# A change to a kernel

A Trainium2 kernel in Tile. Each change is traced through the code before it is run; then its result is given, and at the end why.

## The inputs

From the reference program:

~~~python
kernel_name = 'mk_flamingo_gated_d2_seqx_r4_b9f3e1'
~~~

The reference program's inputs, by name, type and shape:

~~~text
x: float32 [32, 112, 256]
ctx_512: float32 [32, 375, 128]
g_xattn: float32 [2]
g_ffn: float32 [2]
L0_xattn_Wq: float32 [256, 256]
L0_xattn_bq: float32 [256]
L0_xattn_Wk: float32 [128, 256]
L0_xattn_bk: float32 [256]
L0_xattn_Wv: float32 [128, 256]
L0_xattn_bv: float32 [256]
L0_xattn_Wo: float32 [256, 256]
L0_xattn_bo: float32 [256]
L0_ffn_wf: float32 [256, 256]
L0_ffn_uf: float32 [256, 256]
L0_ffn_bf: float32 [256]
L0_ffn_wi: float32 [256, 256]
L0_ffn_ui: float32 [256, 256]
L0_ffn_bi: float32 [256]
L0_ffn_wc: float32 [256, 256]
L0_ffn_uc: float32 [256, 256]
L0_ffn_bc: float32 [256]
L0_ffn_wo: float32 [256, 256]
L0_ffn_uo: float32 [256, 256]
L0_ffn_bo: float32 [256]
L0_ffn_in_c: float32 [256]
L1_xattn_Wq: float32 [256, 1024]
L1_xattn_Wk: float32 [128, 1024]
L1_xattn_Wv: float32 [128, 1024]
L1_xattn_Wo: float32 [1024, 256]
L1_xattn_bo: float32 [256]
L1_ffn_centroids: float32 [64, 256]
L1_ffn_expert_biases: float32 [64]
L1_ffn_Ws_up: float32 [256, 128]
L1_ffn_Ws_down: float32 [128, 256]
L1_ffn_W_up: float32 [64, 256, 128]
L1_ffn_W_down: float32 [64, 128, 256]
~~~

## The kernel

This version passes the check below. Parts that the changes do not touch are left out, as marked.

~~~python
from collections import deque
from contextlib import ExitStack
import concourse.bass as bass
import concourse.tile as tile
from concourse import mybir
from concourse._compat import with_exitstack
from concourse.masks import make_identity
F32 = mybir.dt.float32
F32R = mybir.dt.float32r
BF = mybir.dt.bfloat16
I32 = mybir.dt.int32
AF = mybir.ActivationFunctionType
ALU = mybir.AluOpType
AX = mybir.AxisListType
ET = mybir.EngineType
PSUM = bass.MemoryType.PSUM
DRAM = bass.MemoryType.DRAM
B, S, D = 32, 112, 256
LKV, LKP, DC = 375, 376, 128
NH = 16
KC, NKC = 125, 3
G = 4
NG = B // G
GT = G * S
INNER = 1024
E, F, TOPK = 64, 128, 8
EPS = 1e-5
MAGIC = 0x5F3759DF
REPLACED = -3.0e38
XR, C_W, C_POS, C_TOK = 276, 256, 264, 272
RS = B * S + 128
NT = (B * S * TOPK - E) // 128 + E
NONE = float(1 << 20)
WHY = "built on the chip from counts of at most 3584 rows"
C_BQ, C_BK, C_BV, C_INC, C_BG = 0, 2, 4, 6, 8
R_BO0, R_BOF, R_BO1, R_EB, R_G = 0, 256, 512, 768, 832
NROW = 836
@with_exitstack
def flamingo_kernel(ctx: ExitStack, tc: tile.TileContext, a: dict, out: bass.AP):
    nc = tc.nc
    const = ctx.enter_context(tc.tile_pool(name="const", bufs=1))
    small = ctx.enter_context(tc.tile_pool(name="small", bufs=4))
    dram = ctx.enter_context(tc.tile_pool(name="dram", bufs=1, space=DRAM))
    ident = const.tile([128, 128], F32, tag="ident", name="ident")
    make_identity(nc, ident)
    cols = const.tile([128, 14], F32, tag="cols", name="cols")
    nc.sync.dma_start(cols, a["cols"])
    rows = const.tile([S, NROW], F32, tag="rows", name="rows")
    nc.sync.dma_start(rows, a["rows"].partition_broadcast(S))
    tg = const.tile([S, 4], F32, tag="tg", name="tg")
    nc.scalar.activation(tg, rows[:, R_G : R_G + 4], AF.Tanh)
    xd = dram.tile([B, S, D], F32, tag="xd", name="xd")
    x2d = dram.tile([B, S, D], F32, tag="x2d", name="x2d")
    def layer0():
        with ExitStack() as l0:
            stp = l0.enter_context(tc.tile_pool(name="stp", bufs=1))
            stats = stp.tile([S, B, 2], F32, tag="stats", name="stats")
            eps = stp.tile([S, 1], F32, tag="eps", name="eps")
            nc.gpsimd.memset(eps, EPS)
            xs = [stp.tile([S, G, D], F32, tag=f"x{g}", name=f"x{g}") for g in range(NG)]
            work = l0.enter_context(tc.tile_pool(name="work", bufs=2))
            def row_stats(b):
                st = small.tile([S, 6], F32, tag="bn", name=f"bn_{b}")
                nc.vector.bn_stats(st, xs[b // G][:, b % G, :])
                nc.vector.bn_aggr(stats[:, b, :], st)
            def inverse_std(tag):
                sd = small.tile([S, B], F32, tag="sd", name=f"sd_{tag}", bufs=1)
                nc.scalar.activation(sd, stats[:, :, 1], AF.Sqrt, bias=eps)
                rstd = small.tile([S, B], F32, tag="rstd", name=f"rstd_{tag}", bufs=2)
                nc.vector.reciprocal(rstd, sd)
                return rstd
            def normed_T(g, rstd, dst, psum, tag):
                xn = work.tile([S, G, D], F32, tag="xn", name=f"xn_{tag}_{g}")
# ... lines 74 to 79 left out
                for c in range(2):
                    pt = psum.tile([128, GT], F32, tag="mm", name=f"ptx_{tag}_{g}_{c}")
# ... lines 82 to 86 left out
            def add_gated(b, branch, gate):
                xb = xs[b // G][:, b % G, :]
                nc.vector.scalar_tensor_tensor(xb, branch, tg[:, gate : gate + 1], xb, ALU.mult, ALU.add)
                row_stats(b)
            def softmax_group(pools, tag, score):
                p = pools["p"].tile([S, G, LKV], F32, tag="p", name=f"p_{tag}")
                nmax = small.tile([S, 4], F32, tag="nmax", name=f"nmax_{tag}")
                tot = small.tile([S, 4], F32, tag="tot", name=f"tot_{tag}")
                for h in range(2):
                    ps = pools["ps_s"].tile([S, 2, 512], F32, tag="s", name=f"ps_{tag}_{h}")
# ... lines 97 to 107 left out
                inv = small.tile([S, 4], F32, tag="inv", name=f"inv_{tag}")
# ... lines 109 to 112 left out
            def transposed_group(pools, tag, p, n):
                pT = pools["p"].tile([KC, NKC, 4 * S], F32, tag="pT", name=f"pT_{tag}")
                for kc in range(NKC):
                    pt = pools["ps_t"].tile([KC, 4 * S], F32, tag="t", name=f"pt_{tag}_{kc}")
# ... lines 117 to 125 left out
            def output_rows(pools, tag, b, oT, w, nchunk, bias, gate):
                po = pools["ps_m"].tile([S, D], F32, tag="mm", name=f"po_{tag}_{b}")
                for c in range(nchunk):
                    nc.tensor.matmul(
                        po, oT[:, c, :], w[:, c, :], start=(c == 0), stop=(c == nchunk - 1)
                    )
                t = work.tile([S, D], F32, tag="t", name=f"to_{tag}_{b}")
                nc.vector.tensor_tensor(t, po, rows[:, bias : bias + D], ALU.add)
                add_gated(b, t, gate)
            def run_attention(first, second):
                held = None
                for b in range(B):
                    for g in range(4):
                        p = first(b, g)
                        if held is not None:
                            second(*held)
                        held = (b, g, p)
                second(*held)
            with ExitStack() as att:
                cpool = att.enter_context(tc.tile_pool(name="ctxT", bufs=1))
                cts = [cpool.tile([DC, G, LKV], F32, tag=f"c{g}", name=f"c{g}") for g in range(NG)]
                with ExitStack() as ph:
                    wp = ph.enter_context(tc.tile_pool(name="w0", bufs=1))
                    wq = wp.tile([128, 2, D], F32, tag="wq", name="wq0")
                    wk = wp.tile([DC, D], F32, tag="wk", name="wk0")
                    wv = wp.tile([DC, 2 * D], F32, tag="wv", name="wv0")
                    wo = wp.tile([128, 2, D], F32, tag="wo", name="wo0")
# ... lines 153 to 164 left out
                    par = wp.tile([128, 2], F32, tag="par", name="par")
# ... lines 166 to 169 left out
                    pools = {
                        "p": ph.enter_context(tc.tile_pool(name="p0", bufs=2)),
                        "kv": ph.enter_context(tc.tile_pool(name="kv0", bufs=2)),
                        "ps_s": ph.enter_context(tc.tile_pool(name="ps_s0", bufs=2, space=PSUM)),
                        "ps_t": ph.enter_context(tc.tile_pool(name="ps_t0", bufs=2, space=PSUM)),
                        "ps_m": ph.enter_context(tc.tile_pool(name="ps_m0", bufs=2, space=PSUM)),
# ... lines 176 to 181 left out
                    def queries0(g):
                        xT = kvp.tile([128, 2, GT], F32, tag="xT", name=f"xTa_{g}", bufs=1)
                        normed_T(g, rstd, xT, ps_m, "a0")
                        qm = kvp.tile([128, 2, 2, GT], F32, tag="qm", name=f"qm_{g}")
                        for c in range(2):
                            pq = ps_m.tile([128, GT], F32, tag="mm", name=f"pq0_{g}_{c}")
# ... lines 188 to 198 left out
                    def keys0(b):
                        ct = cts[b // G][:, b % G, :]
                        kT = kvp.tile([128, 2, LKV], F32, tag="kT", name=f"kT0_{b}")
                        for c in range(2):
                            pk = ps_m.tile([128, LKV], F32, tag="mm", name=f"pk0_{b}_{c}")
# ... lines 204 to 209 left out
                        v = kvp.tile([KC, NKC, 2 * D], F32, tag="v", name=f"v0_{b}")
                        for kc in range(NKC):
                            pv = ps_m.tile([KC, 2 * D], F32, tag="mm", name=f"pv0_{b}_{kc}")
# ... lines 213 to 216 left out
                        oT = kvp.tile([128, 2, S], F32, tag="oT", name=f"oT0_{b}")
# ... lines 218 to 224 left out
                        def score(j, dst):
                            h = 4 * g + j
                            c, r0 = h // 8, 32 * (h // 2 % 4)
                            nc.tensor.matmul(
                                dst, qm[r0 : r0 + 32, c, h % 2, j0 : j0 + S], kT[r0 : r0 + 32, c, :],
                                start=True, stop=True,
                            )
                        return softmax_group(pools, f"a0_{b}_{g}", score)
                    def second0(b, g, p):
                        _, v, oT = live[b]
                        pT = transposed_group(pools, f"a0_{b}_{g}", p, g)
                        po = ps_m.tile([128, S], F32, tag="mm", name=f"pav0_{b}_{g}")
# ... lines 237 to 256 left out
                with ExitStack() as ph:
                    wp = ph.enter_context(tc.tile_pool(name="wr", bufs=1))
                    wg = wp.tile([128, 2, 3 * D], F32, tag="wg", name="wg")
                    ug = wp.tile([128, 2, 3 * D], F32, tag="ug", name="ug")
                    wot = wp.tile([128, 2, D], F32, tag="wot", name="wot")
                    uot = wp.tile([128, 2, D], F32, tag="uot", name="uot")
                    for dst, name in ((wg, "wg"), (ug, "ug"), (wot, "wot"), (uot, "uot")):
                        nc.sync.dma_start(dst, a[name].rearrange("(c p) m -> p c m", p=128))
                    rp = ph.enter_context(tc.tile_pool(name="r", bufs=2))
                    ps_g = ph.enter_context(tc.tile_pool(name="ps_g", bufs=2, space=PSUM))
                    ps_m = ph.enter_context(tc.tile_pool(name="ps_mr", bufs=2, space=PSUM))
                    rstd = inverse_std("r")
                    xTs = []
                    def norm_r(g):
                        xT = wp.tile([128, 2, GT], F32, tag=f"xT{g}", name=f"xTr_{g}")
                        normed_T(g, rstd, xT, ps_m, "r")
                        xTs.append(xT)
                    def from_x(t):
                        ps = []
                        for q in range(3):
                            pg = ps_g.tile([128, 2, S], F32, tag=f"g{q}", name=f"pg{q}_{t}")
# ... lines 278 to 286 left out
                    cT = rp.tile([128, 2, S], F32, tag="c", name="c_init")
# ... lines 288 to 292 left out
                    for t in range(B):
# ... lines 294 to 296 left out
                        for q in range(3):
# ... lines 298 to 304 left out
                            gt = rp.tile([128, 2, S], F32, tag=f"gate{q}", name=f"gate{q}_{t}")
# ... lines 306 to 316 left out
                        cT = rp.tile([128, 2, S], F32, tag="c", name=f"c_{t}")
                        nc.vector.tensor_tensor(cT, tanh_g, sig_f, ALU.add)
                    pc = ps_m.tile([S, D], F32, tag="mm", name="pc")
                    for k in range(2):
                        nc.tensor.matmul(pc, cT[:, k, :], uot[:, k, :], start=(k == 0), stop=(k == 1))
                    cterm = rp.tile([S, D], F32, tag="cterm", name="cterm", bufs=1)
                    nc.vector.tensor_tensor(cterm, pc, rows[:, R_BOF : R_BOF + D], ALU.add)
                    for t in range(B):
                        po = ps_m.tile([S, D], F32, tag="mm", name=f"ph_{t}")
# ... lines 326 to 330 left out
                        h = work.tile([S, D], F32, tag="t", name=f"h_{t}")
# ... lines 332 to 336 left out
    def inverse_std(var, n, tag):
        v = small.tile([S, n], F32, tag="rs_v", name=f"rs_v_{tag}")
        y = small.tile([S, n], F32, tag="rs_y", name=f"rs_y_{tag}")
        t = small.tile([S, n], F32, tag="rs_t", name=f"rs_t_{tag}")
        nc.vector.tensor_scalar(v, var, EPS, None, ALU.add)
        nc.vector.tensor_scalar(t.bitcast(I32), v.bitcast(I32), 1, None, ALU.logical_shift_right)
        nc.vector.tensor_scalar(y.bitcast(I32), t.bitcast(I32), -1, MAGIC, ALU.mult, ALU.add)
        for _ in range(4):
            nc.vector.tensor_tensor(t, y, y, ALU.mult)
            nc.vector.scalar_tensor_tensor(t, t, -0.5, v, ALU.mult, ALU.mult)
            nc.vector.scalar_tensor_tensor(y, t, 1.5, y, ALU.add, ALU.mult)
        return y
    def row_stats(x4, tag):
        mv = small.tile([S, G, 2], F32, tag="mv", name=f"mv_{tag}")
        for j in range(G):
            st = small.tile([S, 6], F32, tag="bn", name=f"bn_{tag}_{j}")
            nc.vector.bn_stats(st, x4[:, j, :])
            nc.vector.bn_aggr(mv[:, j, :], st)
            yield
        rstd = inverse_std(mv[:, :, 1], G, tag)
        yield
        return mv, rstd
    def iota(t, pattern, up=0):
        nc.gpsimd.iota(t, pattern=pattern, base=0, channel_multiplier=up,
                       allow_small_or_imprecise_dtypes=True)
    cent = const.tile([128, 2, E], F32, tag="cent", name="cent")
    nc.sync.dma_start(cent, a["centT"].rearrange("(c p) e -> p c e", p=128))
    line = const.tile([128, 128], F32, tag="line", name="line")
    iota(line, [[1, 128]])
    part = const.tile([128, 1], F32, tag="part", name="part")
    iota(part, [[0, 1]], 1)
    before = const.tile([S, S], BF, tag="before", name="before")
    nc.vector.tensor_scalar(before, line[:S, :S], part[:S], None, ALU.is_gt)
    ones = const.tile([128, 128], F32, tag="ones", name="ones")
    nc.vector.memset(ones, 1.0)
    onesb = const.tile([S, S], BF, tag="onesb", name="onesb")
    nc.vector.memset(onesb, 1.0)
    tok0 = const.tile([S, G], F32, tag="tok0", name="tok0")
    iota(tok0, [[S * TOPK, G]], TOPK)
    first_row = const.tile([1, E], F32, tag="first_row", name="first_row")
    iota(first_row, [[RS, E]])
    xbuf = dram.tile([E * RS + 128, XR], F32, tag="xbuf", name="xbuf")
    ybuf = dram.tile([B * S * TOPK, D], F32, tag="ybuf", name="ybuf")
    xTd = dram.tile([NG, 128, 2, GT], F32, tag="xTd", name="xTd")
    pad = const.tile([128, XR], F32, tag="pad", name="pad")
# ... lines 382 to 385 left out
    def scatter(group, *args, **kw):
        ins = nc.gpsimd.indirect_dma_start(*args, **kw).ins
        tc.declare_no_dep(ins, group=group, reason="each row is written once")
        tc.add_to_no_dep_group(group, ins)
    def route(g, x4, pool, psum):
        mv, rstd = yield from row_stats(x4, f"e{g}")
        row = pool.tile([S, G, XR], F32, tag="row", name=f"row_{g}")
# ... lines 393 to 399 left out
        xT = pool.tile([128, 2, GT], F32, tag="xTe", name=f"xTe_{g}")
# ... lines 401 to 416 left out
        biased = pool.tile([S, G, E], F32, tag="biased", name=f"biased_{g}")
        rest = pool.tile([S, G, E], F32, tag="rest", name=f"rest_{g}")
        aff = pool.tile([S, G, E], F32, tag="aff", name=f"aff_{g}")
        mask = pool.tile([S, G, E], BF, tag="mask", name=f"mask_{g}")
# ... lines 421 to 425 left out
        for j in range(G):
            top = small.tile([S, TOPK], F32, tag="top", name=f"top_{g}_{j}")
# ... lines 428 to 438 left out
        nc.tensor.matmul(pr, before, mask, start=False, stop=False, **kw)
# ... lines 440 to 445 left out
        slot = pool.tile([S, G, E], F32, tag="rest", name=f"slot_{g}")
# ... lines 447 to 452 left out
        routing["next"] = small.tile([1, E], F32, tag="next", name=f"next_{g}")
# ... lines 454 to 457 left out
        w = pool.tile([S, G, TOPK], F32, tag="w", name=f"w_{g}")
        for j in range(G):
            for k in range(TOPK):
                junk = small.tile([S, E], F32, tag="junk", name=f"junk_{g}_{j}_{k}", bufs=2)
# ... lines 462 to 470 left out
        tot = small.tile([S, G], F32, tag="wtot", name=f"wtot_{g}")
# ... lines 472 to 478 left out
        pos = pool.tile([S, G, TOPK], I32, tag="pos", name=f"pos_{g}")
# ... lines 480 to 489 left out
    def split(hi, lo, src, scale=None):
        if scale is None:
            nc.scalar.copy(hi, src)
            nc.vector.tensor_tensor(lo, src, hi.bitcast(F32), ALU.subtract)
        else:
            nc.scalar.activation(hi, src, AF.Copy, scale=scale)
            nc.vector.scalar_tensor_tensor(lo, src, scale, hi.bitcast(F32), ALU.mult, ALU.subtract)
    qkd = [dram.tile([4, 128, 2, G, DC], F32, tag=f"qkd{i}", name=f"qkd{i}") for i in range(2)]
    def fold_weights(pool, wvo):
        with ExitStack() as ph:
            wp = ph.enter_context(tc.tile_pool(name="w1", bufs=1))
            ps = ph.enter_context(tc.tile_pool(name="ps_f", bufs=3, space=PSUM))
            wt = {}
            for name, n in (("wq1T", D), ("wk1T", DC), ("wv1T", DC), ("wo1", D)):
                wt[name] = wp.tile([128, 8, n], F32, tag=name, name=name)
                nc.sync.dma_start(wt[name], a[name].rearrange("(c p) m -> p c m", p=128))
            for hg in range(4):
                qk = [wp.tile([128, 2, G, DC], F32R, tag=f"qk{i}", name=f"qk{i}_{hg}", bufs=2) for i in range(2)]
                for odd in range(2):
                    pa = ps.tile([128, 2, 2, DC], F32, tag="f", name=f"pqk_{hg}_{odd}")
# ... lines 510 to 520 left out
            for h4 in range(4):
                for odd in range(2):
                    pa = ps.tile([128, 2, D], F32, tag="f", name=f"pvo_{h4}_{odd}")
# ... lines 524 to 526 left out
                            pa[:, j, :], wt["wv1T"][r, 2 * h4 + j, :], wt["wo1"][r, 2 * h4 + j, :],
                            start=True, stop=True,
                        )
                    hs = slice(4 * h4 + odd, 4 * h4 + 4, 2)
                    split(wvo[0][:, hs], wvo[1][:, hs], pa)
    def attention1():
        with ExitStack() as ph:
            wp = ph.enter_context(tc.tile_pool(name="wvo", bufs=1))
            wvo = [wp.tile([128, NH, D], F32R, tag=f"wvo{i}", name=f"wvo{i}") for i in range(2)]
            gbo = wp.tile([S, D], F32, tag="gbo", name="gbo")
            nc.vector.tensor_scalar(gbo, rows[:, R_BO1 : R_BO1 + D], tg[:, 1:2], None, ALU.mult)
            fold_weights(wp, wvo)
            pool = ph.enter_context(tc.tile_pool(name="a1", bufs=2))
            rpool = ph.enter_context(tc.tile_pool(name="route", bufs=1))
            ps_s = ph.enter_context(tc.tile_pool(name="ps_s", bufs=3, space=PSUM))
            ps_t = ph.enter_context(tc.tile_pool(name="ps_t", bufs=2, space=PSUM))
            ps_m = ph.enter_context(tc.tile_pool(name="ps_m", bufs=1, space=PSUM))
            ps_o = ph.enter_context(tc.tile_pool(name="ps_o", bufs=1, space=PSUM))
            def psum_t(shape, name):
                return ps_t.tile(shape, F32, tag="t", name=name)
            fill = deque()
            def step(n=1):
                for _ in range(n):
                    while fill:
                        try:
                            next(fill[0])
                            break
                        except StopIteration:
                            fill.popleft()
            xgs, xTs, cts, qks, qs = {}, {}, {}, {}, {}
            def context(b):
                raw = pool.tile([DC, LKP], F32, tag="rawT", name=f"rawT_{b}")
                nc.sync.dma_start(raw, a["ctxT"][:, b, :])
                rawn = pool.tile([KC, NKC, DC], F32, tag="rawN", name=f"rawN_{b}")
                nc.sync.dma_start(rawn, a["ctx"][b].rearrange("(c p) d -> p c d", p=KC))
                cT = [pool.tile([DC, LKP], F32R, tag=f"cT{i}", name=f"cT{i}_{b}", bufs=6) for i in range(2)]
                cN = [pool.tile([KC, NKC, DC], F32R, tag=f"cN{i}", name=f"cN{i}_{b}", bufs=6) for i in range(2)]
                for t, r in ((cT, raw), (cN, rawn)):
                    nc.gpsimd.tensor_copy(t[0], r)
                    nc.gpsimd.tensor_tensor(t[1], r, t[0].bitcast(F32), ALU.subtract)
                cts[b] = (cT, cN)
            def load_x(g):
                xgs[g] = pool.tile([S, G, D], F32, tag="xg", name=f"xg_{g}")
                nc.sync.dma_start(xgs[g], xd[g * G : (g + 1) * G].rearrange("b s d -> s b d"))
            def prepare(g):
                x4 = xgs[g]
                mv, rstd = yield from row_stats(x4, f"a{g}")
                xn = pool.tile([S, G, D], F32, tag="xn", name=f"xn_{g}", bufs=1)
                for j in range(G):
                    nc.vector.tensor_scalar(
                        xn[:, j, :], x4[:, j, :], mv[:, j, 0:1], rstd[:, j : j + 1],
                        ALU.subtract, ALU.mult,
                    )
                    yield
                nc.gpsimd.tensor_tensor(
                    x4, x4, gbo.unsqueeze(1).to_broadcast([S, G, D]), ALU.add
                )
                xT = [pool.tile([128, 2, GT], F32R, tag=f"xT{i}", name=f"xT{i}_{g}") for i in range(2)]
                for c in range(2):
                    pt = psum_t([128, GT], f"ptn_{g}_{c}")
                    for j in range(G):
                        nc.tensor.transpose(
                            pt[:, j * S : (j + 1) * S], xn[:, j, c * 128 : (c + 1) * 128],
                            ident[:S, :S],
                        )
                    split(xT[0][:, c, :], xT[1][:, c, :], pt)
                    yield
                xTs[g] = xT
            def load_qk(k):
                qks[k] = [pool.tile([128, 2, G, DC], F32R, tag=f"qk{i}", name=f"qk{i}_{k}") for i in range(2)]
                for i in range(2):
                    nc.sync.dma_start(qks[k][i].bitcast(F32), qkd[i][k % 4])
            def queries(k, j):
                w, xT = qks[k], xTs[k // 4]
                pq = ps_m.tile([128, GT], F32, tag="m", name=f"pq_{k}_{j}")
                n = 0
                for u, v in ((0, 0), (0, 1), (1, 0)):
                    for c in range(2):
                        nc.tensor.matmul(
                            pq, w[u][:, c, j, :], xT[v][:, c, :], start=(n == 0), stop=(n == 5)
                        )
                        n += 1
                q = [pool.tile([128, GT], F32R, tag=f"q{i}", name=f"q{i}_{k}_{j}", bufs=7) for i in range(2)]
                split(q[0], q[1], pq)
                qs[k, j] = q
            po = {}
            class Item:
                def __init__(self, n):
                    self.n, self.k, self.b4 = n, n // 4, n % 4
                    self.g, self.hg = n // 16, n // 4 % 4
                    self.b = self.g * G + self.b4
                    self.p = pool.tile([S, G, LKP], F32, tag="p", name=f"p_{n}")
                    self.nmax = small.tile([S, 4], F32, tag="nmax", name=f"nmax_{n}")
                    self.tot = small.tile([S, 4], F32, tag="tot", name=f"tot_{n}")
                    self.inv = small.tile([S, 4], F32, tag="inv", name=f"inv_{n}")
                    self.pT = {}
                def scores(self, j):
                    cT, q = cts[self.b][0], qs[self.k, j]
                    ps = ps_s.tile([S, LKP], F32, tag="s", name=f"ps_{self.n}_{j}")
                    t = slice(self.b4 * S, (self.b4 + 1) * S)
                    for i, (u, v) in enumerate(((0, 0), (0, 1), (1, 0))):
                        nc.tensor.matmul(ps, q[u][:, t], cT[v], start=(i == 0), stop=(i == 2))
                    nc.vector.tensor_reduce(
                        self.nmax[:, j : j + 1], ps[:, :LKV], AX.X, ALU.max, negate=True
                    )
                    nc.scalar.activation(
                        self.p[:, j, :LKV], ps[:, :LKV], AF.Exp,
                        bias=self.nmax[:, j : j + 1], accum_out=self.tot[:, j : j + 1],
                    )
                def normalise(self, j0):
                    js = slice(j0, j0 + 2)
                    nc.vector.reciprocal(self.inv[:, js], self.tot[:, js])
                    nc.vector.tensor_scalar(
                        self.p[:, j0, :LKV], self.p[:, j0, :LKV], self.inv[:, j0 : j0 + 1],
                        None, ALU.mult,
                    )
                    j1 = j0 + 1
                    nc.scalar.activation(
                        self.p[:, j1, :LKV], self.p[:, j1, :LKV], AF.Copy,
                        scale=self.inv[:, j1 : j1 + 1],
                    )
                def transpose(self, kc):
                    pt = psum_t([KC, GT], f"pt_{self.n}_{kc}")
                    for j in range(4):
                        nc.tensor.transpose(
                            pt[:, j * S : (j + 1) * S], self.p[:, j, kc * KC : (kc + 1) * KC],
                            ident[:S, :S],
                        )
                    pT = [pool.tile([KC, GT], F32R, tag=f"pT{i}", name=f"pT{i}_{self.n}_{kc}", bufs=4) for i in range(2)]
                    split(pT[0], pT[1], pt)
                    self.pT[kc] = pT
                def attend(self, kc):
                    if kc == 0:
                        self.pu = ps_m.tile([128, GT], F32, tag="m", name=f"pu_{self.n}")
                    cN, pT = cts[self.b][1], self.pT[kc]
                    for i, (u, v) in enumerate(((0, 0), (1, 0), (0, 1))):
                        nc.tensor.matmul(
                            self.pu, cN[u][:, kc, :], pT[v],
                            start=(kc == 0 and i == 0), stop=(kc == 2 and i == 2),
                        )
                    if kc == 2:
                        self.u = [pool.tile([128, GT], F32R, tag=f"u{i}", name=f"u{i}_{self.n}") for i in range(2)]
                        split(self.u[0], self.u[1], self.pu)
                def output(self):
                    if self.hg == 0 and self.b4 % 2 == 0:
                        po[self.b4 // 2] = ps_o.tile(
                            [S, 2, D], F32, tag=f"o{self.b4 // 2}", name=f"po_{self.n}"
                        )
                    o = po[self.b4 // 2][:, self.b4 % 2, :]
                    for i, (u, v) in enumerate(((0, 0), (0, 1), (1, 0))):
                        for j in range(4):
                            nc.tensor.matmul(
                                o, self.u[u][:, j * S : (j + 1) * S], wvo[v][:, 4 * self.hg + j, :],
                                start=(self.hg == 0 and self.b4 % 2 == 0 and i == 0 and j == 0),
                                stop=(self.hg == 3 and self.b4 % 2 == 1 and i == 2 and j == 3),
                                skip_group_check=True,
                            )
                    if self.hg == 3:
                        xb = xgs[self.g][:, self.b4, :]
                        nc.vector.scalar_tensor_tensor(xb, o, tg[:, 1:2], xb, ALU.mult, ALU.add)
                        if self.b4 == 3:
                            nc.sync.dma_start(
                                x2d[self.g * G : (self.g + 1) * G].rearrange("b s d -> s b d"),
                                xgs[self.g],
                            )
                            fill.append(route(self.g, xgs[self.g], rpool, psum_t))
            load_x(0)
            for b in range(5):
                context(b)
            load_qk(0)
            for _ in prepare(0):
                pass
            for j in range(4):
                queries(0, j)
            items = {0: Item(0)}
            for j in range(4):
                items[0].scores(j)
            items[0].normalise(0)
            items[0].normalise(2)
            N = 16 * NG
            for n in range(N):
                it, prev = items[n], items.pop(n - 1, None)
                nx = items[n + 1] = Item(n + 1) if n + 1 < N else None
                g, hg, b4, k = it.g, it.hg, it.b4, it.k
                if b4 == 0 and k + 1 < 4 * NG:
                    load_qk(k + 1)
                if hg == 1 and b4 == 0 and g + 1 < NG:
                    load_x(g + 1)
                if hg == 2 and b4 == 0 and g + 1 < NG:
                    fill.appendleft(prepare(g + 1))
                if n % 16 >= 12 and it.b + 5 < B:
                    context(it.b + 5)
                if nx:
                    nx.scores(0)
                    nx.scores(1)
                if prev:
                    prev.output()
                step(2)
                it.transpose(0)
                it.transpose(1)
                if nx:
                    nx.normalise(0)
                it.attend(0)
                if nx:
                    nx.scores(2)
                step(1)
                it.transpose(2)
                it.attend(1)
                if k + 1 < 4 * NG and b4 < 3:
                    queries(k + 1, b4)
                    if b4 == 2:
                        queries(k + 1, 3)
                if nx:
                    nx.scores(3)
                step(1)
                it.attend(2)
                if nx:
                    nx.normalise(2)
            items[N - 1].output()
            while fill:
                step()
    def experts():
        with ExitStack() as ph:
            wp = ph.enter_context(tc.tile_pool(name="we", bufs=1))
            w = wp.tile([128, E, 512], F32, tag="w", name="w")
            for i in range(4):
                nc.scalar.dma_start(w[:, i * 16 : (i + 1) * 16], a["w"][:, i * 16 : (i + 1) * 16])
            wflat = w.rearrange("p e f -> p (e f)")
            xs = wp.tile([S, B, D], F32, tag="xs", name="xs")
            nc.sync.dma_start(xs, x2d.rearrange("b s d -> s b d"))
            su = wp.tile([128, 2, F], F32, tag="su", name="su")
            nc.sync.dma_start(su, a["ws_up"].rearrange("(c p) f -> p c f", p=128))
            sdn = wp.tile([F, D], F32, tag="sdn", name="sdn")
            nc.sync.dma_start(sdn, a["ws_down"])
            slot1 = wp.tile([128, NT], F32, tag="slot1", name="slot1")
            rowi = wp.tile([1, NT], I32, tag="rowi", name="rowi")
            wcol = wp.tile([1, NT], I32, tag="wcol", name="wcol")
            k8 = wp.tile([128, TOPK], F32, tag="k8", name="k8")
            iota(k8, [[1, TOPK]])
            with ExitStack() as p2:
                tp = p2.enter_context(tc.tile_pool(name="tiles", bufs=1))
                pl = p2.enter_context(tc.tile_pool(name="pl", bufs=1, space=PSUM))
                nxt = routing["next"]
                nxi = tp.tile([1, E], I32, tag="nxi", name="nxi")
                nc.vector.tensor_copy(nxi, nxt)
                for e in range(E):
                    r = nc.values_load(
                        nxi[:1, e : e + 1], engines=(ET.SP,), min_val=0, max_val=E * RS - 128,
                        skip_runtime_bounds_check_because=WHY,
                    )
                    nc.sync.dma_start(xbuf[bass.ds(r, 128), :], pad)
                cnt = tp.tile([1, E], F32, tag="cnt", name="cnt")
                nc.vector.tensor_tensor(cnt, nxt, first_row, ALU.subtract)
                pcc = pl.tile([E, 1], F32, tag="pcc", name="pcc")
                nc.tensor.matmul(pcc, cnt, ones[:1, :1], start=True, stop=True)
                full = tp.tile([E, B * S // 128], F32, tag="full", name="full")
                iota(full, [[128, B * S // 128]])
                cc = tp.tile([E, 1], F32, tag="cc", name="cc")
                nc.vector.tensor_copy(cc, pcc)
                nt = tp.tile([E, 1], F32, tag="nt", name="nt")
                nc.vector.tensor_scalar(full, full, cc, 0.0, ALU.is_lt, ALU.add, accum_out=nt)
                upto = tp.tile([E, E], F32, tag="upto", name="upto")
                nc.vector.tensor_scalar(upto, line[:E, :E], part[:E], None, ALU.is_ge)
                pe = pl.tile([E, 1], F32, tag="pe", name="pe")
                nc.tensor.matmul(pe, upto, nt, start=True, stop=True)
                end = tp.tile([E, 1], F32, tag="end", name="end")
                nc.vector.tensor_copy(end, pe)
                ti = tp.tile([128, NT], F32, tag="ti", name="ti")
                iota(ti, [[1, NT]])
                past = tp.tile([E, NT], F32, tag="past", name="past")
                nc.vector.tensor_scalar(past, ti[:E], end, None, ALU.is_ge)
                ntb = tp.tile([E, 128], F32, tag="ntb", name="ntb")
                nc.vector.tensor_scalar(ntb, ones[:E], nt, None, ALU.mult)
                pex = pl.tile([128, NT], F32, tag="pex", name="pex")
                nc.tensor.matmul(pex, ones[:E], past, start=True, stop=True)
                pst = pl.tile([128, NT], F32, tag="pst", name="pst")
                nc.tensor.matmul(pst, ntb, past, start=True, stop=True)
                nc.vector.tensor_tensor(ti, ti, pst, ALU.subtract)
                nc.vector.tensor_scalar(ti, ti, 128.0, None, ALU.mult)
                nc.vector.scalar_tensor_tensor(ti, pex, float(RS), ti, ALU.mult, ALU.add)
                nc.vector.tensor_scalar(ti, ti, float(E * RS), None, ALU.min)
                nc.vector.tensor_copy(rowi, ti[:1])
                nc.vector.tensor_scalar(slot1, ti, part, 1.0, ALU.add, ALU.add)
                nc.vector.tensor_scalar(past[:1], pex[:1], float(E - 1), 512.0, ALU.min, ALU.mult)
                nc.vector.tensor_copy(wcol, past[:1])
            ps_t = ph.enter_context(tc.tile_pool(name="ps_te", bufs=2, space=PSUM))
            ps_u = ph.enter_context(tc.tile_pool(name="ps_u", bufs=2, space=PSUM))
            ps_y = ph.enter_context(tc.tile_pool(name="ps_y", bufs=2, space=PSUM))
            def shared(g, pool):
                xT = pool.tile([128, 2, GT], F32, tag="xTs", name=f"xTs_{g}")
                nc.sync.dma_start(xT, xTd[g])
                pu = ps_u.tile([F, GT], F32, tag="u", name=f"pus_{g}")
                for k in range(2):
                    nc.tensor.matmul(pu, su[:, k, :], xT[:, k, :], start=(k == 0), stop=(k == 1))
                h = pool.tile([F, GT], F32, tag="hs", name=f"hs_{g}")
                nc.scalar.activation(h, pu, AF.Silu)
                for j in range(G):
                    py = ps_y.tile([S, D], F32, tag="y", name=f"pys_{g}_{j}")
                    nc.tensor.matmul(py, h[:, j * S : (j + 1) * S], sdn, start=True, stop=True)
                    xb = xs[:, g * G + j, :]
                    nc.vector.scalar_tensor_tensor(xb, py, tg[:, 3:4], xb, ALU.mult, ALU.add)
            with tc.tile_pool(name="sh", bufs=2) as pool:
                for g in range(NG):
                    shared(g, pool)
            def load(i, pool):
                r = nc.values_load(
                    rowi[:1, i : i + 1], engines=(ET.SP,), min_val=0, max_val=E * RS,
                    skip_runtime_bounds_check_because=WHY,
                )
                xr = pool.tile([128, XR], F32, tag="xr", name=f"xr_{i}", bufs=5)
                nc.sync.dma_start(xr, xbuf[bass.ds(r, 128), :])
                return xr
            def column(i, engine):
                return nc.values_load(
                    wcol[:1, i : i + 1], engines=(engine,), min_val=0, max_val=(E - 1) * 512,
                    skip_runtime_bounds_check_because=WHY,
                )
            def up(i, xr, pool):
                wu = pool.tile([128, 2, F], F32, tag="wu", name=f"wu_{i}")
                nc.scalar.copy(
                    wu.rearrange("p c f -> p (c f)"),
                    wflat[:, bass.ds(column(i, ET.Activation), 2 * F)],
                )
                pt = ps_t.tile([128, 2, 128], F32, tag="t", name=f"pte_{i}")
                for c in range(2):
                    nc.tensor.transpose(pt[:, c, :], xr[:, c * 128 : (c + 1) * 128], ident)
                xT = pool.tile([128, 2, 128], F32, tag="xT", name=f"xT_{i}")
                nc.vector.tensor_copy(xT, pt)
                pu = ps_u.tile([F, 128], F32, tag="u", name=f"pu_{i}")
                for c in range(2):
                    nc.tensor.matmul(pu, wu[:, c, :], xT[:, c, :], start=(c == 0), stop=(c == 1))
                h = pool.tile([F, 128], F32, tag="h", name=f"h_{i}")
                nc.scalar.activation(h, pu, AF.Silu)
                wd = pool.tile([128, 2], F32, tag="wd", name=f"wd_{i}")
                junk = pool.tile([128, 2, TOPK], F32, tag="junk", name=f"junk_{i}")
                for m, src in enumerate((xr[:, C_W : C_W + TOPK], k8)):
                    nc.vector.scalar_tensor_tensor(
                        junk[:, m], xr[:, C_POS : C_POS + TOPK], slot1[:, i : i + 1], src,
                        ALU.is_equal, ALU.mult, accum_out=wd[:, m : m + 1],
                    )
                to = pool.tile([128, 1], I32, tag="to", name=f"to_{i}", bufs=6)
                nc.vector.tensor_scalar(to, wd[:, 1:2], xr[:, C_TOK : C_TOK + 1], None, ALU.add)
                return h, wd, to
            def down(i, h, wd, to, pool):
                py = ps_y.tile([128, D], F32, tag="y", name=f"py_{i}")
                nc.tensor.matmul(
                    py, h, wflat[:, bass.ds(column(i, ET.PE) + 2 * F, D)], start=True, stop=True
                )
                y = pool.tile([128, D], F32, tag="y", name=f"y_{i}", bufs=6)
                nc.scalar.activation(y, py, AF.Copy, scale=wd[:, 0:1])
                scatter(
                    "y", ybuf, bass.IndirectOffsetOnAxis(ap=to, axis=0), y, None,
                    bounds_check=B * S * TOPK - 1, oob_is_err=False,
                )
            with tc.tile_pool(name="e", bufs=3) as pool:
                ahead = deque(load(i, pool) for i in range(3))
                held = None
                for i in range(NT):
                    if i + 3 < NT:
                        ahead.append(load(i + 3, pool))
                    done = up(i, ahead.popleft(), pool)
                    if held is not None:
                        down(*held, pool)
                    held = (i, *done)
                down(*held, pool)
            with tc.tile_pool(name="ec", bufs=2) as pool:
                for b in range(B):
                    yb = pool.tile([S, TOPK, D], F32, tag="yb", name=f"yb_{b}")
                    (nc.sync if b % 2 else nc.scalar).dma_start(
                        yb,
                        ybuf[b * S * TOPK : (b + 1) * S * TOPK].rearrange("(s k) d -> s k d", k=TOPK),
                    )
                    yr = pool.tile([S, D], F32, tag="yr", name=f"yr_{b}")
                    nc.vector.tensor_reduce(yr, yb.rearrange("s k d -> s d k"), AX.X, ALU.add)
                    xb = xs[:, b, :]
                    nc.vector.scalar_tensor_tensor(xb, yr, tg[:, 3:4], xb, ALU.mult, ALU.add)
                    if b % G == G - 1:
                        g = b // G
                        nc.gpsimd.dma_start(
                            out[g * G : (g + 1) * G].rearrange("b s d -> s b d"),
                            xs[:, g * G : (g + 1) * G, :],
                        )
    layer0()
    attention1()
    with tc.manual_schedule(engines={ET.SP}):
        experts()
def kernel(**inputs):
    import numpy as np
    import concourse.bacc as bacc
    from concourse.bass_utils import run_bass_kernel_spmd as run
    i = {k: np.asarray(v) for k, v in inputs.items()}
    def col(*names):
        return [i[n].reshape(2, 128).T for n in names]
    wv = i["L0_xattn_Wv"].reshape(DC, NH // 2, 2, 16)
    wv0 = np.zeros((DC, NH // 2, 2, 2, 16), np.float32)
    wv0[:, :, 0, 0] = wv[:, :, 0]
    wv0[:, :, 1, 1] = wv[:, :, 1]
    ctxT = np.zeros((DC, B, LKP), np.float32)
    ctxT[:, :, :LKV] = i["ctx_512"].transpose(2, 0, 1)
    arrays = {
        "x": i["x"],
        "ctxT": ctxT,
        "ctx": i["ctx_512"],
        "cols": np.concatenate(
            col("L0_xattn_bq", "L0_xattn_bk", "L0_xattn_bv", "L0_ffn_in_c",
                "L0_ffn_bc", "L0_ffn_bi", "L0_ffn_bf"), 1),
        "rows": np.concatenate(
            [i[n] for n in ("L0_xattn_bo", "L0_ffn_bo", "L1_xattn_bo",
                            "L1_ffn_expert_biases", "g_xattn", "g_ffn")]),
        "wq0": i["L0_xattn_Wq"],
        "wk0": i["L0_xattn_Wk"],
        "wv0": wv0.reshape(DC, 2 * D),
        "wo0": i["L0_xattn_Wo"],
        "wg": np.concatenate([i["L0_ffn_wc"].T, i["L0_ffn_wi"].T, i["L0_ffn_wf"].T], 1),
        "ug": np.concatenate([i["L0_ffn_uc"].T, i["L0_ffn_ui"].T, i["L0_ffn_uf"].T], 1),
        "wot": i["L0_ffn_wo"].T,
        "uot": i["L0_ffn_uo"].T,
        "wq1T": i["L1_xattn_Wq"].T,
        "wk1T": i["L1_xattn_Wk"].T,
        "wv1T": i["L1_xattn_Wv"].T,
        "wo1": i["L1_xattn_Wo"],
        "centT": i["L1_ffn_centroids"].T,
        "ws_up": i["L1_ffn_Ws_up"],
        "ws_down": i["L1_ffn_Ws_down"],
        "w": np.concatenate(
            [i["L1_ffn_W_up"].reshape(E, 2, 128, F).transpose(2, 0, 1, 3).reshape(128, E, 2 * F),
             i["L1_ffn_W_down"].transpose(1, 0, 2)], 2),
    }
    arrays = {f"in_{k}": np.ascontiguousarray(v) for k, v in arrays.items()}
    nc = bacc.Bacc("TRN2", target_bir_lowering=False, num_devices=1)
    aps = {
        k[3:]: nc.dram_tensor(k, v.shape, mybir.dt.from_np(v.dtype), kind="ExternalInput").ap()
        for k, v in arrays.items()
    }
    out = nc.dram_tensor("out", (B, S, D), F32, kind="ExternalOutput").ap()
    with tile.TileContext(nc) as tc:
        flamingo_kernel(tc, aps, out)
    return run(nc, [arrays], core_ids=[0]).results[0]["out"]
~~~

## The check

Each version is built for the chip and then run in the instruction-level simulator with its race detector on. The run must end, and the outputs must be finite and agree with the reference within bounds. A version can fail by a data race, a semaphore race, a deadlock, NaN or inf, wrong values, a read of memory that it has not written, or a refusal by the build. The simulator fills memory that was never written with NaN and refuses most reads of bytes that still belong to an earlier tile. Tile gives a tile its slot at its first write; tiles of one tag take their slots in the order in which the code first writes them, while other ready work may be reordered; a deadlock over slots is found when the kernel is built.

## Change 1, to the kernel above

~~~diff
--- before.py
+++ after.py
@@ -724,18 +724,17 @@
                 step(2)
                 it.transpose(0)
                 it.transpose(1)
-                if nx:
-                    nx.normalise(0)
-                it.attend(0)
-                if nx:
-                    nx.scores(2)
-                step(1)
-                it.transpose(2)
-                it.attend(1)
                 if k + 1 < 4 * NG and b4 < 3:
                     queries(k + 1, b4)
                     if b4 == 2:
                         queries(k + 1, 3)
+                if nx:
+                    nx.normalise(0)
+                    nx.scores(2)
+                it.attend(0)
+                step(1)
+                it.transpose(2)
+                it.attend(1)
                 if nx:
                     nx.scores(3)
                 step(1)
@@ -907,7 +906,8 @@
                             xs[:, g * G : (g + 1) * G, :],
                         )
     layer0()
-    attention1()
+    with tc.manual_schedule(engines={ET.PE, ET.DVE, ET.Activation, ET.SP}):
+        attention1()
     with tc.manual_schedule(engines={ET.SP}):
         experts()
 def kernel(**inputs):
~~~

### Trace

1. The diff, hunk by hunk.
   - Hunk 1, `queries(k + 1, b4)` and the extra `queries(k + 1, 3)`: moved from between `attend(1)` and `attend(2)` to before `attend(0)`. They touch PSUM tag "m" (ps_m, one slot), tags q0/q1 (7 slots), qk and xT.
   - Hunk 1, `nx.normalise(0)` and `nx.scores(2)`: both now stand before `it.attend(0)`. They touch tag "s" (3 slots), p, nmax, tot and inv.
   - Hunk 2: `attention1()` runs under `manual_schedule` for PE, DVE, Activation and SP. Pool stays free. No shape or pool size changes.

2. Does tag "m" block with PE in code order? `pu` is first written in `attend(0)` and last read by the split in `attend(2)`. Each `pq` is written by six matmuls, then released by `split(q[0], q[1], pq)`. At n=0 the order is pq_1_0, pu_0. At n=2 it is pq_1_2, pq_1_3, pu_2. At n=127 only pu is made. No pq falls inside a pu's life, and prepare uses `psum_t`. Each wait on "m" points at an earlier split. The old placement would have put pq inside pu's life, so the move matters once PE is in order.

3. Do seven q slots suffice? Before n=4k+2, q(k,0..3) and q(k+1,0..1) take six. `queries(k+1,2)` takes the seventh and `queries(k+1,3)` needs an eighth. The last reader of q(k,0) is scores(0) of item 4k+3, which is `nx` at n=4k+2, and `nx.scores(0)` stands before the queries. The slot is released by earlier code. q(k,2) and q(k,3) are still live, and `nx.scores(2)` and `nx.scores(3)` read them intact. At n=4k+3 nothing is queried and `nx` reads q(k+1,·), all made by then.

4. Are the operands of the earlier queries ready? Take `xTs[(k+1)//4]` at n%16=12. `prepare(g+1)` enters at n%16=8 and is put at the left of `fill`. It yields 5 times in row_stats, 4 for xn and 2 for xT; the twelfth `next` sets `xTs`. Items 8, 9 and 10 give 12 steps. The key exists two items early. `load_qk(k+1)` is coded at b4=0 before its first query, and qk_{k-1} was last read at n=4(k-1)-2, so two slots are enough.

5. Other slots in code order.
   - "s": each ps is read by reduce and exp before the fourth is needed.
   - "p": p_{n+1} is first written in iteration n; p_{n-1} was last read by `transpose(2)` in iteration n-1. Two suffice.
   - pT, 4 slots: at most two tiles are live, because `attend(0)` precedes `transpose(2)`.
   - u, 2 slots: u_n is read by output at n+1.
   - po: o0 of a new g is first written after the prior g's b4=1 read at hg=3.
   - cT/cN, 6 slots: at n%16=12, batches 4g to 4g+5 make six; at 13, batch 4g has been released by `attend(2)`.

6. Does moving `nx.normalise(0)` read something unwritten? It needs tot 0 and 1, written by `nx.scores(0)` and `nx.scores(1)` earlier in the iteration. `normalise(2)` still follows `scores(3)`. These touch p_{n+1}, whereas `attend` reads pT_n.

7. Could SP block itself? `load_x(g+1)` at n=16g+4 needs the slot of xg_{g-1}. Its x2d store is coded at n=16g, earlier on SP. `route(g-1)` also reads it, entering at n=16g with 16 steps before n=16g+4. The first five are row_stats; the rest is left out. Even if its reads came later, DVE is a separate queue, and the next SP load needed is `load_qk` at n=16g+8, giving 32 steps. Only a backlog of more than 52 steps per group could defeat this; route's yields are partly hidden, so this stays a residual risk.

8. Could route hold both "t" slots over a yield? `pr` is accumulated with `start=False, stop=False`, so one tile may be held and one slot remains for `psum_t` in transpose. Whether a second is held is in left-out lines. fold_weights also has hidden lines; the printed wvo part writes `pa`, then splits it, with three slots.

9. Accumulation in po: only the even b4, at hg=0, i=0, j=0, has start set; the odd half finds its bits clear. The Trainium skill (PSUM) states that a first_mm clears the bank's bits and that matmuls complete in program order. The sequence of `output` calls is unchanged, so the sums hold. Data waits remain generated for every tile, with Pool's copies ordered by them.

10. Weighing. No printed line gives a cycle, a stale read or a changed value. The riskiest new access is `pq` in the one-slot "m" with PE in order, closed by `split(q[0], q[1], pq)` before `attend(0)` first writes pu. The remaining risk is a slot deadlock through route's hidden yields. The forecast is a pass.

Verdict before the run: it passes the check (chance of passing: 83 in 100).

### Result

The version passed the check.

## Why change 1 passed

A near version deadlocked:

~~~text
DeadlockException: Deadlock detected!
Tile row_1_14242 (needed by I-14243, InstMemset from kernel.py::393) is waiting for a slot of tag 'row' of pool 'route' (bufs=1); all of that tag's slots are held by row_0_12274.
Tile qk0_3_11218 (needed by I-11220, InstDMACopy from kernel.py::598) is waiting for a slot of tag 'qk0' of pool 'a1' (bufs=2); all of that tag's slots are held by qk0_1_10434, qk0_2_10820.
Tile pq_1_0_10493 (needed by I-10494, InstMatmult from kernel.py::605) is waiting for a slot of tag 'm' of pool 'ps_m' (bufs=1); all of that tag's slots are held by pu_0_10471.
[cut]
~~~

From that version to this one:

~~~diff
--- before.py
+++ after.py
@@ -725,16 +725,15 @@
                 it.transpose(0)
                 it.transpose(1)
-                if nx:
-                    nx.normalise(0)
-                it.attend(0)
-                if nx:
-                    nx.scores(2)
-                step(1)
-                it.transpose(2)
-                it.attend(1)
                 if k + 1 < 4 * NG and b4 < 3:
                     queries(k + 1, b4)
                     if b4 == 2:
                         queries(k + 1, 3)
+                if nx:
+                    nx.normalise(0)
+                    nx.scores(2)
+                it.attend(0)
+                step(1)
+                it.transpose(2)
+                it.attend(1)
                 if nx:
                     nx.scores(3)
~~~

The likeliest place to break was tag "m" of `ps_m`, which has one slot (`bufs=1`) shared by `pq` and `pu`. `manual_schedule` keeps PE in code order.

In the near version `it.attend(0)` gave the slot to `pu_0`, and `queries(k + 1, b4)` then asked for it. `pu_0` is released only after `split(self.u[0], self.u[1], self.pu)`, and that split needs the matmuls of `it.attend(2)`, coded after the query on PE. The query's first matmul therefore waited for work queued behind it. The message names this pair: `pq_1_0_10493`, needed by I-10494, waits for 'm', held by `pu_0_10471`. The waits of `row_1` and `qk0_3` are likely stalls behind it; the text is cut.

In this version `queries` stands before `it.attend(0)`. The slot passes from `pq` to `pu` through `split(q[0], q[1], pq)`, which needs only matmuls already issued, and then from `pu` to the next `pq` through the split in `attend(2)`.

The rule comes from the code and the message: on an in-order engine, a slot's release must not depend on an instruction coded after the one that waits for it. The order without `manual_schedule` passed, where PE was not pinned to code order and pq could likely be placed outside pu's life. The near version yields no program.

On a chip. No chip run of this version is shown, and a pass in the simulator leaves that open.

The trace in hindsight. The forecast was right, and step 2 decided it: it found that the old placement "would have put pq inside pu's life", which is the pair in the message.

Step 7 has a false bound: "Only a backlog of more than 52 steps per group could defeat this". Its own count gives 32 steps from n=16g to n=16g+8, where `load_qk` is queued on SP behind the blocked `load_x`. A last route read of `xg` on DVE coded later than that could already close a cycle. 52 is 64 steps per group less 12 for `prepare`, a throughput figure.

The slot and step counts in 3, 4 and 5 recount correctly. Steps 7 and 8 rested on left-out lines of `route`, and step 8 on those of `fold_weights` too; the pass settles their slot doubts for the build.

To carry over. When a change pins PE to code order, check each one-slot PSUM tag shared by two accumulations: the second tile's first write must be coded after all the PE work that the first tile's release needs.
